# Attention pipeline rework: token-pair layout, second score bank pair, vT with whole 128-column blocks, and new slots for layernorm, softmax and quantization

A Trainium2 kernel in raw Bass for eight cores, reviewed for correctness before it was run.

## The reference

~~~python
import numpy as np
import jax
import jax.numpy as jnp
def _softmax(x, axis=-1):
    return jax.nn.softmax(x, axis=axis)
def _gelu(x):
    return jax.nn.gelu(x, approximate=True)
def _silu(x):
    return jax.nn.silu(x)
def _sigmoid(x):
    return jax.nn.sigmoid(x)
def _layernorm(x, axis=-1, eps=1e-5):
    m = jnp.mean(x, axis=axis, keepdims=True)
    v = jnp.var(x, axis=axis, keepdims=True)
    return (x - m) / jnp.sqrt(v + eps)
def _scatter_add(tgt, idx, src, axis=0):
    return tgt.at[idx].add(src)
def _segment_sum(src, seg, n):
    return jax.ops.segment_sum(src, seg, n)
kernel_name = 'mk_seq_preln_d1_jaxref_1024_ae75c6'
def setup_inputs(seed: int = 0):
    np.random.seed(seed)
    _w = jnp.asarray
    def _L0_attn_setup():
        import jax, jax.numpy as jnp
        import numpy as np
        N_HEADS = 16
        SCALE = 8.0
        key = jax.random.key(seed)
        k1, k2, k3, k4 = jax.random.split(key, 4)
        b, n, d_model, inner = (8, 2048, 1024, 1024)
        x = jax.random.normal(k1, (b, n, d_model), dtype=jnp.float32)
        Wqkv = jax.random.normal(k2, (3 * inner, d_model), dtype=jnp.float32) * (1.0 / np.sqrt(d_model))
        Wproj = jax.random.normal(k3, (d_model, inner), dtype=jnp.float32) * (1.0 / np.sqrt(inner))
        bproj = jax.random.normal(k4, (d_model,), dtype=jnp.float32) * 0.01
        return {'x': x, 'Wqkv': Wqkv, 'Wproj': Wproj, 'bproj': bproj}
    _L0_attn_in = _L0_attn_setup()
    def _L0_ffn_setup():
        import jax, jax.numpy as jnp
        import numpy as np
        HIDDEN = 1024
        INNER = 4096
        def _weight_quant(w):
            scale = 1.0 / jnp.clip(jnp.mean(jnp.abs(w)), 1e-05)
            wq = jnp.clip(jnp.round(w * scale), -1.0, 1.0) / scale
            return w + jax.lax.stop_gradient(wq - w)
        def _act_quant(x):
            scale = 127.0 / jnp.clip(jnp.max(jnp.abs(x), axis=-1, keepdims=True), 1e-05)
            xq = jnp.clip(jnp.round(x * scale), -128.0, 127.0) / scale
            return x + jax.lax.stop_gradient(xq - x)
        def _bitlinear(x, w):
            return jnp.einsum('bsi,oi->bso', _act_quant(x), _weight_quant(w))
        key = jax.random.key(seed)
        k0, k1, k2, k3 = jax.random.split(key, 4)
        x = jax.random.normal(k0, (4, 2048, HIDDEN), dtype=jnp.float32)
        w_gate = jax.random.normal(k1, (INNER, HIDDEN), dtype=jnp.float32) / np.sqrt(HIDDEN)
        w_up = jax.random.normal(k2, (INNER, HIDDEN), dtype=jnp.float32) / np.sqrt(HIDDEN)
        w_down = jax.random.normal(k3, (HIDDEN, INNER), dtype=jnp.float32) / np.sqrt(INNER)
        return {'x': x, 'w_gate': w_gate, 'w_up': w_up, 'w_down': w_down}
    _L0_ffn_in = _L0_ffn_setup()
    _d = {
        "L0_attn_x": _L0_attn_in["x"],
        "L0_attn_Wqkv": _L0_attn_in["Wqkv"],
        "L0_attn_Wproj": _L0_attn_in["Wproj"],
        "L0_attn_bproj": _L0_attn_in["bproj"],
        "L0_ffn_w_gate": _L0_ffn_in["w_gate"],
        "L0_ffn_w_up": _L0_ffn_in["w_up"],
        "L0_ffn_w_down": _L0_ffn_in["w_down"],
    }
    _x0 = _d["L0_attn_x"]
    _d["L0_attn_x"] = jax.random.normal(jax.random.fold_in(jax.random.key(seed), 1), (32, 2048, 1024), dtype=_x0.dtype)
    del _x0
    return _d
def reference(L0_attn_x, L0_attn_Wqkv, L0_attn_Wproj, L0_attn_bproj, L0_ffn_w_gate, L0_ffn_w_up, L0_ffn_w_down):
    def _L0_attn_ref(x, Wqkv, Wproj, bproj):
        import jax, jax.numpy as jnp
        import numpy as np
        N_HEADS = 16
        SCALE = 8.0
        b, n, _ = x.shape
        qkv = jnp.einsum('bnm,fm->bnf', x, Wqkv)
        qkv = qkv.reshape(b, n, N_HEADS, -1)
        dh = qkv.shape[3] // 3
        q, k, v = (qkv[..., :dh], qkv[..., dh:2 * dh], qkv[..., 2 * dh:])
        scores = jnp.einsum('bnhd,bngd->bnhg', q, k) / SCALE
        attn = jax.nn.softmax(scores, axis=-1)
        out = jnp.einsum('bnhg,bngd->bnhd', attn, v)
        out = out.reshape(b, n, -1)
        return jnp.einsum('bni,mi->bnm', out, Wproj) + bproj
    def _L0_ffn_ref(x, w_gate, w_up, w_down):
        import jax, jax.numpy as jnp
        import numpy as np
        HIDDEN = 1024
        INNER = 4096
        def _weight_quant(w):
            scale = 1.0 / jnp.clip(jnp.mean(jnp.abs(w)), 1e-05)
            wq = jnp.clip(jnp.round(w * scale), -1.0, 1.0) / scale
            return w + jax.lax.stop_gradient(wq - w)
        def _act_quant(x):
            scale = 127.0 / jnp.clip(jnp.max(jnp.abs(x), axis=-1, keepdims=True), 1e-05)
            xq = jnp.clip(jnp.round(x * scale), -128.0, 127.0) / scale
            return x + jax.lax.stop_gradient(xq - x)
        def _bitlinear(x, w):
            return jnp.einsum('bsi,oi->bso', _act_quant(x), _weight_quant(w))
        gate = jax.nn.silu(_bitlinear(x, w_gate))
        up = _bitlinear(x, w_up)
        return _bitlinear(gate * up, w_down)
    x = L0_attn_x
    x = x + _L0_attn_ref(_layernorm(x, axis=-1), L0_attn_Wqkv, L0_attn_Wproj, L0_attn_bproj)
    x = x + _L0_ffn_ref(_layernorm(x, axis=-1), L0_ffn_w_gate, L0_ffn_w_up, L0_ffn_w_down)
    return x
~~~

## The kernel before

This version passed the check below.

Parts that the change does not touch are left out, as marked.

~~~python
import numpy as np
import ml_dtypes
import concourse.bass as bass
import concourse.mybir as mybir
from concourse.bass_utils import run_bass_kernel_spmd
from contextlib import ExitStack
F32 = mybir.dt.float32
BF16 = mybir.dt.bfloat16
FP8 = mybir.dt.float8e4
ALU = mybir.AluOpType
AF = mybir.ActivationFunctionType
AX = mybir.AxisListType
MAGIC = float(np.float32(1.5 * 2.0 ** 23))
NEG = -30080.0
EPS = 1e-5
D = 1024
FI = 4096
TOK = 512
NSUB = 4
NQ = 96
N_CORES = 8
AV_SLOT = {4: (0, 0), 6: (1, 0), 9: (0, 1), 11: (1, 1)}
AVEV_SLOT = {5: (0, 0), 7: (1, 0), 10: (0, 1), 12: (1, 1)}
PROJ_SLOT = {8: (0, 0), 10: (0, 1), 13: (1, 0), 15: (1, 1)}
PEV_SLOT = {9: (0, 0), 11: (0, 1), 14: (1, 0), 16: (1, 1)}
XNT_SLOT = {17: (0,), 18: (1,), 19: (2,), 20: (3,), 21: (4, 5), 22: (6, 7)}
STAT_SLOT = {2: 0, 3: 1, 4: 2, 5: 3}
APPLY_SLOT = {9: 0, 11: 1, 13: 2, 15: 3}
SCORE_SLOT = {17: (0, 0), 18: (0, 1), 20: (1, 0), 21: (1, 1)}
SUM_SLOTS = (0, 1, 3, 4, 6, 7, 9, 10, 12, 13, 15, 16, 18, 19, 21, 22)
QUANT_SLOTS = (3, 6, 7, 8, 10, 12, 13, 14, 15, 16, 17)
def _consts():
    ident = np.eye(128, dtype=ml_dtypes.bfloat16)
    r = np.arange(128) % 2
    c = np.arange(512) % 2
    mask = np.where(r[:, None] == c[None, :], 0.0, NEG).astype(ml_dtypes.bfloat16)
    ones = np.ones((128, 128), dtype=np.float32)
    first = np.zeros((128, 128), dtype=ml_dtypes.bfloat16)
    first[[0, 64]] = 1.0
    return ident, mask, ones, first
def build_nc(nt):
    n_tok = nt * TOK
    ntot = nt * NSUB
    n0 = 1 if nt >= 4 else 0
    n1 = n0 + max(1, (6 * nt) // 16)
    np1 = -(-NQ // (n1 - n0))
    np2 = -(-NQ // (nt - n1))
    nc = bass.Bass("TRN2", target_bir_lowering=False)
    x_h = nc.dram_tensor("x", [n_tok, D], F32, kind="ExternalInput").ap()
    wqkvT_h = nc.dram_tensor("wqkvT", [D, 3 * D], F32, kind="ExternalInput").ap()
    wprojT_h = nc.dram_tensor("wprojT", [D, D], F32, kind="ExternalInput").ap()
    bproj_h = nc.dram_tensor("bproj", [1, D], F32, kind="ExternalInput").ap()
    wgT_h = nc.dram_tensor("wgT", [D, FI], F32, kind="ExternalInput").ap()
    wuT_h = nc.dram_tensor("wuT", [D, FI], F32, kind="ExternalInput").ap()
    wdT_h = nc.dram_tensor("wdT", [FI, D], F32, kind="ExternalInput").ap()
    out_h = nc.dram_tensor("out", [n_tok, D], F32, kind="ExternalOutput").ap()
    xnew_h = nc.dram_tensor("xnew_scr", [n_tok, D], F32).ap()
    wgq_h = nc.dram_tensor("wgq_scr", [8, 128, FI], FP8).ap()
    wuq_h = nc.dram_tensor("wuq_scr", [8, 128, FI], FP8).ap()
    wdq_h = nc.dram_tensor("wdq_scr", [128, 32 * D], FP8).ap()
# ... lines 61 to 65 left out
    def quant_src(p, stage):
        if p < 64:
            w = wgT_h if p < 32 else wuT_h
            m, qd = (p % 32) // 4, p % 4
            return stage[:], w[m * 128:(m + 1) * 128, qd * 1024:(qd + 1) * 1024]
        k = p - 64
        return stage[:], wdT_h[k * 128:(k + 1) * 128, :]
    def quant_dst(p, q8):
        if p < 64:
            w = wgq_h if p < 32 else wuq_h
            m, qd = (p % 32) // 4, p % 4
            return (w[qd * 2:qd * 2 + 2, :, m * 512:(m + 1) * 512].rearrange("c p f -> p c f"),
                    q8[:].rearrange("p (c f) -> p c f", c=2))
        k = p - 64
        return wdq_h[:, k * 1024:(k + 1) * 1024], q8[:]
    def pair(pr, j, b):
        return (b % 2) * 64 + pr * 32 + (b // 2) * 16 + j
    def slot_pieces(it, c, npi, first, slots):
        base = (it - first) * npi
        return [base + q for q in range(npi) if slots[q * len(slots) // npi] == c and base + q < NQ]
    with ExitStack() as ctx:
        e = ctx.enter_context
        c_id = e(nc.sbuf_tensor("c_id", [128, 128], BF16))
        c_ones = e(nc.sbuf_tensor("c_ones", [128, 128], F32))
        c_first = e(nc.sbuf_tensor("c_first", [128, 128], BF16))
        c_nhalf = e(nc.sbuf_tensor("c_nhalf", [128, 4], F32))
        nthr = e(nc.sbuf_tensor("nthr", [128, 4], F32))
        thr = e(nc.sbuf_tensor("thr", [128, 4], F32))
        wm127 = e(nc.sbuf_tensor("wm127", [128, 4], F32))
        acc_sb = e(nc.sbuf_tensor("acc_sb", [128, NQ], F32))
        gam = e(nc.sbuf_tensor("gam", [128, 64], F32))
        agm = e(nc.sbuf_tensor("agm", [128, 4], F32))
        lns = e(nc.sbuf_tensor("lns", [128, 64], F32))
        smx = e(nc.sbuf_tensor("smx", [128, 128], F32))
        ln2 = e(nc.sbuf_tensor("ln2", [128, 96], F32))
        P = [e(nc.psum_tensor(f"pb{i}", [128, 512], F32)) for i in range(8)]
        sem_names = [
            "s_const", "s_bias", "s_wp", "s_wp2", *[f"s_wq{j}" for j in range(6)],
            *[f"s_xl{s}" for s in range(NSUB)], *[f"s_xr{s}" for s in range(NSUB)], *[f"s_xo{s}" for s in range(NSUB)],
            "s_stg0", "s_stg1", "s_qo0", "s_qo1",
            *[f"s_wg{c}" for c in range(8)], *[f"s_wu{c}" for c in range(8)],
# ... lines 107 to 113 left out
        SM = {n: e(nc.semaphore(n)) for n in sem_names}
        AB = (nc.sbuf_base + 31) // 32 * 32
        KB = 1024
# ... lines 117 to 136 left out
        q8 = [at(f"q8_{i}", [128, D], FP8, 191 * KB + KB * i) for i in range(2)]
        c_mask = at("c_mask", [128, 512], BF16, 190 * KB)
        c_bias = at("c_bias", [128, D], BF16, 201 * KB)
        wg_sb = [at(f"wg{c}", [128, FI], FP8, 4 * KB * c) for c in range(8)]
# ... lines 141 to 147 left out
        xq_fm = [at(f"xq_fm{i}", [128, D], BF16, 160 * KB + 2 * KB * i) for i in range(2)]
        xnb = [at(f"xnb{i}", [128, D], F32, 164 * KB + 4 * KB * i) for i in range(5)]
        outb = [at(f"outb{i}", [128, D], F32, 184 * KB + 4 * KB * i) for i in range(2)]
        xc = at("xc", [128, D], F32, 197 * KB)
        xc_0 = at("xc_0", [128, D], F32, 144 * KB)
        xq_tm_0 = at("xq_tm_0", [128, D], BF16, 148 * KB)
        PG, PU, PD, PT = [P[0], P[1]], [P[2], P[3]], [P[4], P[5]], [P[6], P[7]]
        block = e(nc.Block())
        def sync_body(sync):
            def load_ln(t, s):
                r = t * TOK + s * 128
                if t >= 1:
                    sync.wait_ge(SM["v_xn"], 4 * (t - 1) + s + 1)
# ... lines 161 to 170 left out
            def load_xn(k):
                if k >= 5:
                    sync.wait_ge(SM["v_o"], 2 * (k - 4))
                elif k >= 3:
                    sync.wait_ge(SM["v_pT"], 4 * nt)
                else:
                    sync.wait_ge(SM["v_xn"], 4 * nt)
                sync.wait_ge(SM[f"s_xo{k % NSUB}"], 16 * (k // NSUB + 1))
                sync.dma_start(out=xnb[k % 5][:], in_=xnew_h[k * 128:(k + 1) * 128, :]).then_inc(SM[f"s_xb{k % 5}"], 16)
            load_ln(0, 0)
            sync.dma_start(out=c_id[:], in_=ident_h).then_inc(SM["s_const"], 16)
            sync.dma_start(out=c_mask[:], in_=mask_h).then_inc(SM["s_const"], 16)
            sync.dma_start(out=c_ones[:], in_=ones_h).then_inc(SM["s_const"], 16)
            sync.dma_start(out=c_first[:], in_=first_h).then_inc(SM["s_const"], 16)
            for s in range(1, NSUB):
                load_ln(0, s)
            for it in range(nt + 1):
                for c in range(24):
# ... lines 189 to 202 left out
                    if it == nt and c == 0:
                        for p in range(2):
                            sync.wait_ge(SM[f"s_qo{p}"], 16 * (NQ // 2))
                        sync.wait_ge(SM["t_qkv"], 24 * nt)
                        sync.wait_ge(SM["t_S"], 2 * nt)
# ... lines 208 to 231 left out
        def gpsimd_body(g):
            def stage_load(n):
                dst, src = quant_src(n % NQ, stage[n % 2])
                g.dma_start(out=dst, in_=src).then_inc(SM[f"s_stg{n % 2}"], 16)
            def quant_store(p):
                g.wait_ge(SM["v_q"], p + 1)
                dst, src = quant_dst(p, q8[p % 2])
                g.dma_start(out=dst, in_=src).then_inc(SM[f"s_qo{p % 2}"], 16)
                if p + 2 < NQ:
                    stage_load(NQ + p + 2)
            def load_wqkv(j):
                g.dma_start(out=wqkv[:].rearrange("p (m f) -> p m f", m=8)[:, :, j * 512:(j + 1) * 512],
                            in_=wqkvT_h.rearrange("(m p) f -> p m f", p=128)[:, :, j * 512:(j + 1) * 512]
                            ).then_inc(SM[f"s_wq{j}"], 16)
            def rstd(t):
                L = 32 * (t % 2)
                g.wait_ge(SM["v_st1"], t + 1)
                g.tensor_tensor(lns[:, L + 12:L + 16], lns[:, L + 8:L + 12], c_nhalf[:], ALU.pow).then_inc(SM["g_rs1"], 1)
            g.memset(c_nhalf[:], -0.5)
            g.memset(c_bias[:], 0.0).then_inc(SM["g_zero"], 1)
            g.drain()
            load_wqkv(0)
            rstd(0)
            for j in range(1, 6):
                if j == 5 and nt > 1:
                    rstd(1)
                load_wqkv(j)
            g.dma_start(out=wproj[0:64, :].rearrange("d (h f) -> d h f", h=16),
                        in_=wprojT_h.rearrange("(h d) f -> d h f", d=64)).then_inc(SM["s_wp"], 16)
# ... lines 261 to 265 left out
            def rstd_ffn(k):
                L = 48 * (k % 2)
                g.wait_ge(SM["v_st2"], k + 1)
                g.tensor_tensor(ln2[:, L + 3:L + 4], ln2[:, L + 2:L + 3], c_nhalf[:, 0:1], ALU.pow).then_inc(SM["g_rs"], 1)
            for it in range(nt + 1):
                for c in range(24):
                    if n0 <= it < n1:
                        for p in slot_pieces(it, c, np1, n0, SUM_SLOTS):
                            g.wait_ge(SM["a_abs"], p + 1)
                            stage_load(p + 2)
                    if n1 <= it < nt:
                        for p in slot_pieces(it, c, np2, n1, QUANT_SLOTS):
                            quant_store(p)
                    if 1 <= it and it + 1 < nt and c == 7:
                        rstd(it + 1)
                    if it == nt - 1 and c == 5:
                        rstd_ffn(0)
            for k in range(1, ntot):
                rstd_ffn(k)
        def tensor_body(t):
            def xnT(tt, g):
                s, qq = g // 2, g % 2
                bank = P[4 + g % 2]
                t.wait_ge(SM["v_xn"], 4 * tt + s + 1)
                if tt >= 2 and g < 2:
                    t.wait_ge(SM["v_pe"], 8 * (tt - 1))
                if tt * 8 + g >= 2:
                    t.wait_ge(SM["a_xnT"], 8 * tt + g - 1)
                for kk in range(4):
                    mc = qq * 4 + kk
                    ins = t.matmul(bank[:, kk * 128:(kk + 1) * 128], xn_tm[s][:, mc * 128:(mc + 1) * 128], c_id[:],
                                   start=True, stop=True)
                ins.then_inc(SM["t_xnT"], 1)
            def qkv(it, c):
                n = 24 * it + c
# ... lines 301 to 305 left out
                if n >= 2:
                    t.wait_ge(SM["a_qkv"], n - 1)
                for hh in range(2):
                    col = c * 128 + hh * 64
                    for m in range(8):
                        w = wqkv[:, m * 3072 + col:m * 3072 + col + 64]
                        xf = xn_fm[it % 2]
                        t.matmul(bank[0:64, hh * 256:(hh + 1) * 256], w, xf[:, m * 512:m * 512 + 256],
                                 start=(m == 0), stop=(m == 7))
                        ins = t.matmul(bank[64:128, hh * 256:(hh + 1) * 256], w, xf[:, m * 512 + 256:(m + 1) * 512],
                                       start=(m == 0), stop=(m == 7))
                ins.then_inc(SM["t_qkv"], 1)
            def scores(it, pr, jh):
                if jh == 0:
                    if pr == 0:
                        t.wait_ge(SM["a_qkv"], 24 * it + 16)
                    if it + pr >= 1:
                        t.wait_ge(SM["v_s1"], 4 * it + 2 * pr)
                    for half in range(2):
                        t.matmul(P[2 + half][:], c_id[:], c_mask[:], start=True, stop=False)
                for j in range(8 * jh, 8 * jh + 8):
                    for b in range(4):
                        for half in range(2):
                            cs = slice(pair(pr, j, b) * 32, pair(pr, j, b) * 32 + 32)
                            rows = slice(64 * half, 64 * half + 64)
                            ins = t.matmul(P[2 + half][32 * b:32 * b + 32, j * 32:(j + 1) * 32],
                                           q_sb[rows, cs], k_sb[rows, cs], start=False, stop=(j == 15))
                if jh == 1:
                    ins.then_inc(SM["t_S"], 1)
            def vT(a, g):
                if g == 0:
                    t.wait_ge(SM["a_qkv"], 24 * (a + 1))
                    if a + 1 < nt:
                        t.wait_ge(SM["a_xnT"], 8 * (a + 2))
                    else:
                        t.wait_ge(SM["a_xq"], 2)
                if g >= 2:
                    t.wait_ge(SM["a_Vt"], 8 * a + g - 1)
                for i in range(4):
                    for b in range(4):
                        u = pair(g // 4, 4 * (g % 4) + i, b)
                        ins = t.matmul(P[4 + g % 2][32 * b:32 * b + 32, i * 128:(i + 1) * 128],
                                       v_sb[:, u * 32:u * 32 + 32], c_id[:], start=True, stop=True)
                ins.then_inc(SM["t_Vt"], 1)
            def av(a, pr, half):
                n = 4 * a + 2 * half + pr
                if a + 1 == n1 and half == 0 and pr == 0:
                    t.wait_ge(SM["v_scale"], 1)
                t.wait_ge(SM["v_pT"], 4 * a + 2 * pr + half + 1)
                t.wait_ge(SM["a_Vt"], 8 * a + 4 * pr + 4)
                if n >= 1:
                    t.wait_ge(SM["a_AV"], n)
                    t.wait_ge(SM["v_AV"], n)
                for j in range(16):
                    for b in range(4):
                        rows = slice(32 * b, 32 * b + 32)
                        col = (pr * 16 + j) * 128 + half * 64
                        o3 = P[6 + b // 2][64 * (b % 2):64 * (b % 2) + 64, :].rearrange("p (h t) -> p h t", h=16)
                        ins = t.matmul(o3[:, :, 2 * j:2 * j + 2],
                                       v_th[rows, col:col + 64], pT[2 * pr + half][rows, j * 32:(j + 1) * 32],
                                       start=True, stop=True)
                ins.then_inc(SM["t_AV"], 1)
            def proj(a, half, pc):
                if a == 0 and half == 0 and pc == 0:
# ... lines 370 to 376 left out
                if pc == 0:
                    t.wait_ge(SM["a_AV"], 4 * a + 2 * half + 2)
                    t.wait_ge(SM["v_AV"], 4 * a + 2 * half + 2)
                for h in range(16):
                    for bp in range(2):
                        rows = slice(64 * bp, 64 * bp + 64)
                        t.matmul(P[4 + bp][:], attn_fm[half][rows, h * 128:(h + 1) * 128],
                                 wproj[rows, h * 1024 + pc * 512:h * 1024 + (pc + 1) * 512],
                                 start=(h == 0), stop=False)
                for bp in range(2):
                    rows = slice(64 * bp, 64 * bp + 64)
                    ins = t.matmul(P[4 + bp][:], c_first[rows, :], c_bias[rows, pc * 512:(pc + 1) * 512],
                                   start=False, stop=True)
                ins.then_inc(SM["t_pj"], 1)
            def xqT(k, b):
                t.wait_ge(SM["v_xq"], k + 1)
                if k >= 2:
                    t.wait_ge(SM["a_hq"], 8 * (k - 2) + 7 + b)
                elif k == 1:
                    t.wait_ge(SM["a_AV"], 4 * nt)
                    t.wait_ge(SM["v_AV"], 4 * nt)
                else:
                    t.wait_ge(SM["v_pe"], 8 * (nt - 1))
                bank = PT[b] if k >= 1 else P[4 + b]
                xt = xq_tm[k % 2] if k >= 1 else xq_tm_0
                for kk in range(4):
                    j = b * 4 + kk
                    ins = t.matmul(bank[:, kk * 128:(kk + 1) * 128],
                                   xt[:, j * 128:(j + 1) * 128], c_id[:], start=True, stop=True)
                ins.then_inc(SM["t_xqT"], 1)
            def hqT(k, b):
                t.wait_ge(SM["v_hq"], 4 * k + b // 2 + 1)
# ... lines 409 to 414 left out
                for kk in range(4):
                    j = b * 4 + kk
                    ins = t.matmul(PT[b % 2][:, kk * 128:(kk + 1) * 128],
                                   hq_tm[:, j * 128:(j + 1) * 128], c_id[:], start=True, stop=True)
                ins.then_inc(SM["t_hqT"], 1)
            def gate(k, pc):
                jg = k * 8 + pc
# ... lines 422 to 428 left out
                for m in range(8):
                    ins = t.matmul(PG[jg % 2][:], xq_fm[k % 2][:, m * 128:(m + 1) * 128],
                                   wg_sb[pc][:, m * 512:(m + 1) * 512], start=(m == 0), stop=(m == 7))
                ins.then_inc(SM["t_g"], 1)
            def up(k, pc):
                jg = k * 8 + pc
                if k == 0:
                    t.wait_ge(SM[f"s_wu{pc}"], 16)
                    t.wait_ge(SM["v_s1"], 4 * nt)
                if jg >= 2:
                    t.wait_ge(SM["v_m"], jg - 1)
                for m in range(8):
                    ins = t.matmul(PU[jg % 2][:], xq_fm[k % 2][:, m * 128:(m + 1) * 128],
                                   wu_sb[pc][:, m * 512:(m + 1) * 512], start=(m == 0), stop=(m == 7))
                ins.then_inc(SM["t_u"], 1)
            def down(k, pc):
                pcd, q = pc // 4, pc % 4
# ... lines 446 to 453 left out
                for m in range(8 * q, 8 * q + 8):
                    ins = t.matmul(PD[pcd][:], hq_fm[k % 2][:, m * 128:(m + 1) * 128],
                                   wd_sb[q][:, (m - 8 * q) * 1024 + pcd * 512:(m - 8 * q) * 1024 + (pcd + 1) * 512],
                                   start=(m == 0), stop=(m == 31))
                if q == 3:
                    ins.then_inc(SM["t_d"], 1)
            t.wait_ge(SM["s_const"], 64)
            for g in range(8):
                xnT(0, g)
            for it in range(nt):
                for c in range(24):
                    qkv(it, c)
                    if it == n1 and c == 0:
                        t.wait_ge(SM["a_abs"], NQ)
                        if it >= 2:
                            t.wait_ge(SM["a_AV"], 4 * (it - 1))
                        t.matmul(P[6][:, 0:NQ], c_ones[:], acc_sb[:], start=True, stop=True).then_inc(SM["t_sum"], 1)
                    if it >= 1 and c < 4:
                        vT(it - 1, 2 * c)
                        vT(it - 1, 2 * c + 1)
                    if it >= 1 and c in AV_SLOT:
                        av(it - 1, *AV_SLOT[c])
                    if it >= 1 and c in PROJ_SLOT:
                        proj(it - 1, *PROJ_SLOT[c])
                    if c in SCORE_SLOT:
                        scores(it, *SCORE_SLOT[c])
                    if it + 1 < nt and c in XNT_SLOT:
                        for g in XNT_SLOT[c]:
# ... lines 482 to 526 left out
        def scalar_body(sc):
            def xnT_ev(tt, g):
                s, qq = g // 2, g % 2
                sc.wait_ge(SM["t_xnT"], 8 * tt + g + 1)
                dst = xn_fm[tt % 2][:].rearrange("p (m t) -> p m t", m=8)[:, qq * 4:qq * 4 + 4, s * 128:(s + 1) * 128]
                sc.copy(dst, P[4 + g % 2][:].rearrange("p (m t) -> p m t", m=4)).then_inc(SM["a_xnT"], 1)
            def qkv_ev(it, c):
                sc.wait_ge(SM["t_qkv"], 24 * it + c + 1)
                if it >= 1 and c == 0:
                    sc.wait_ge(SM["t_S"], 2 * it)
                if it >= 1 and c == 16:
                    sc.wait_ge(SM["t_Vt"], 8 * it)
                h = 2 * (c % 8)
                src = P[c % 2][:].rearrange("p (hh u t) -> p u hh t", hh=2, t=2)
                dst = [q_sb, k_sb, v_sb][c // 8][:].rearrange("p (u h t) -> p u h t", h=16, t=2)[:, :, h:h + 2, :]
                if c < 8:
                    ins = sc.mul(dst, src, 0.125)
                else:
                    ins = sc.copy(dst, src)
                ins.then_inc(SM["a_qkv"], 1)
            def vT_ev(a, g):
                sc.wait_ge(SM["t_Vt"], 8 * a + g + 1)
                if a >= 1 and g == 0:
                    sc.wait_ge(SM["t_AV"], 4 * a)
                sc.copy(v_th[:, g * 512:(g + 1) * 512], P[4 + g % 2][:]).then_inc(SM["a_Vt"], 1)
            def expo(it, pr, half):
                sc.wait_ge(SM["v_s1"], 4 * it + 2 * pr + half + 1)
                sc.activation(sm[2 * pr + half][:], sm[2 * pr + half][:], AF.Exp).then_inc(SM["a_exp"], 1)
            def av_ev(a, pr, half):
                sc.wait_ge(SM["t_AV"], 4 * a + 2 * half + pr + 1)
                if a >= 1 and pr == 0:
                    sc.wait_ge(SM["t_pj"], 4 * (a - 1) + 2 * half + 2)
                dst = attn_fm[half][:].rearrange("p (h pr bh w) -> p pr bh h w", h=16, pr=2, bh=2)[:, pr, 0, :, :]
                sc.copy(dst, P[6][:].rearrange("p (h w) -> p h w", h=16)).then_inc(SM["a_AV"], 1)
            def abs_sum(p):
                sc.wait_ge(SM[f"s_stg{p % 2}"], 16 * (p // 2 + 1))
                sc.activation(stage[p % 2][:], stage[p % 2][:], AF.Abs, accum_out=acc_sb[:, p:p + 1]).then_inc(SM["a_abs"], 1)
            def xq_ev(k, b):
                sc.wait_ge(SM["t_xqT"], 2 * k + b + 1)
# ... lines 566 to 569 left out
            def hq_ev(k, b):
                sc.wait_ge(SM["t_hqT"], 8 * k + b + 1)
                if k == 0 and b == 0:
                    for s in range(NSUB):
                        sc.wait_ge(SM[f"s_xo{s}"], 16 * nt)
                if k >= 2:
# ... lines 576 to 586 left out
            for it in range(nt):
                for c in range(24):
                    qkv_ev(it, c)
                    if it >= 1 and c < 4:
                        vT_ev(it - 1, 2 * c)
                        vT_ev(it - 1, 2 * c + 1)
                    if it >= 1 and c in AV_SLOT:
                        av_ev(it - 1, *AV_SLOT[c])
                    if c in (19, 20):
                        expo(it, 0, c - 19)
                    if c in (22, 23):
                        expo(it, 1, c - 22)
                    if it + 1 < nt and c in XNT_SLOT:
                        for g in XNT_SLOT[c]:
                            xnT_ev(it + 1, g)
                    if n0 <= it < n1:
                        for p in slot_pieces(it, c, np1, n0, SUM_SLOTS):
                            abs_sum(p)
                    if it == nt - 1 and c in (17, 18):
                        xq_ev(0, c - 17)
            a = nt - 1
            for g in range(8):
                vT_ev(a, g)
            for pc in range(8):
                if pc < 4:
                    av_ev(a, pc % 2, pc // 2)
                silu(0, pc)
            xq_ev(1, 0)
            xq_ev(1, 1)
            for k in range(1, ntot + 1):
# ... lines 617 to 625 left out
        def vector_body(v):
            TS = v.tensor_scalar
            TT = v.tensor_tensor
            STT = v.scalar_tensor_tensor
            def stats(tt, s):
                L = 32 * (tt % 2)
                v.wait_ge(SM[f"s_xl{s}"], 16 * (tt + 1))
                v.bn_stats(ln2[:, 12 * s:12 * s + 6], x_ln[s][:, 0:512])
                v.bn_stats(ln2[:, 12 * s + 6:12 * s + 12], x_ln[s][:, 512:1024])
                v.drain()
                v.bn_aggr(lns[:, L + 2 * s:L + 2 * s + 2], ln2[:, 12 * s:12 * s + 12])
                if s == NSUB - 1:
                    v.drain()
                    TS(lns[:, L + 8:L + 12].rearrange("p s -> p s ()"),
                       lns[:, L:L + 8].rearrange("p (s k) -> p s k", k=2)[:, :, 1:2],
                       EPS, None, ALU.add).then_inc(SM["v_st1"], 1)
            def apply(tt, s):
                L = 32 * (tt % 2)
                if s == 0:
                    v.wait_ge(SM["g_rs1"], tt + 1)
                if tt >= 1:
                    v.wait_ge(SM["t_xnT"], 8 * (tt - 1) + 2 * s + 2)
                TS(xn_tm[s][:], x_ln[s][:], lns[:, L + 2 * s:L + 2 * s + 1], lns[:, L + 12 + s:L + 13 + s],
                   ALU.subtract, ALU.mult).then_inc(SM["v_xn"], 1)
            def soft1(it, pr, half):
                i = 2 * pr + half
                S3 = P[2 + half][:].rearrange("p (j k) -> p j k", j=16)
                mx = smx[:, 32 * i:32 * i + 16]
                v.wait_ge(SM["t_S"], 2 * it + pr + 1)
                v.reduce_max(mx, S3, axis=AX.X, negate=True)
                v.drain()
                TT(sm[i][:].rearrange("p (j k) -> p j k", j=16), S3,
                   mx.rearrange("p j -> p j ()").broadcast_to([128, 16, 32]), ALU.add).then_inc(SM["v_s1"], 1)
            def soft2(it, pr, half):
                i = 2 * pr + half
                E3 = sm[i][:].rearrange("p (j k) -> p j k", j=16)
                su = smx[:, 32 * i + 16:32 * i + 32]
                v.wait_ge(SM["a_exp"], 4 * it + i + 1)
                v.reduce_sum(su, E3, axis=AX.X)
                v.drain()
                v.reciprocal(su, su)
                v.drain()
                TT(p_sb[:].rearrange("p (j k) -> p j k", j=16), E3,
                   su.rearrange("p j -> p j ()").broadcast_to([128, 16, 32]), ALU.mult)
                if it >= 1:
                    v.wait_ge(SM["t_AV"], 4 * (it - 1) + 2 * half + pr + 1)
                v.drain()
                v.transpose(pT[i][:], p_sb[:]).then_inc(SM["v_pT"], 1)
            def av_ev(a, pr, half):
                v.wait_ge(SM["t_AV"], 4 * a + 2 * half + pr + 1)
                if a >= 1 and pr == 0:
                    v.wait_ge(SM["t_pj"], 4 * (a - 1) + 2 * half + 2)
                dst = attn_fm[half][:].rearrange("p (h pr bh w) -> p pr bh h w", h=16, pr=2, bh=2)[:, pr, 1, :, :]
                v.tensor_copy(dst, P[7][:].rearrange("p (h w) -> p h w", h=16)).then_inc(SM["v_AV"], 1)
            def pj_ev(a, half, pc):
                v.wait_ge(SM["t_pj"], 4 * a + 2 * half + pc + 1)
                for bp in range(2):
                    v.wait_ge(SM[f"s_xr{2 * half + bp}"], 16 * (a + 1))
                for bp in range(2):
                    xs = x_res[2 * half + bp][:, pc * 512:(pc + 1) * 512]
                    TT(xs, P[4 + bp][:], xs, ALU.add).then_inc(SM["v_pe"], 1)
            def scales():
                v.wait_ge(SM["t_sum"], 1)
                v.reduce_sum(thr[:, 0:3], P[6][:, 0:NQ].rearrange("p (w n) -> p w n", w=3), axis=AX.X)
                v.drain()
                TS(wm127[:, 0:3], thr[:, 0:3], 1.0 / (D * FI), 1e-5, ALU.mult, ALU.max)
                v.drain()
                TS(thr[:, 0:3], wm127[:, 0:3], 0.5, None, ALU.mult)
                TS(nthr[:, 0:3], wm127[:, 0:3], -0.5, None, ALU.mult).then_inc(SM["v_scale"], 1)
                v.drain()
                TS(wm127[:, 0:2], wm127[:, 0:2], 1.0 / 127.0, None, ALU.mult)
            def quantize(p):
                n, w = NQ + p, p // 32
                st = stage[n % 2]
                v.wait_ge(SM[f"s_stg{n % 2}"], 16 * (n // 2 + 1))
                TS(neg8[:], st[:], nthr[:, w:w + 1], None, ALU.is_lt, saturate=False)
                if p >= 2:
                    v.wait_ge(SM[f"s_qo{p % 2}"], 16 * (p // 2))
                v.drain()
                STT(q8[p % 2][:], st[:], thr[:, w:w + 1], neg8[:], ALU.is_gt, ALU.subtract,
                    saturate=False).then_inc(SM["v_q"], 1)
                v.drain()
            def ln_stats(k):
                L = 48 * (k % 2)
# ... lines 710 to 715 left out
                v.drain()
                TS(ln2[:, L + 2:L + 3], ln2[:, L + 1:L + 2], EPS, None, ALU.add).then_inc(SM["v_st2"], 1)
                TS((xc if k >= 1 else xc_0)[:], xs[:], ln2[:, L + 0:L + 1], None, ALU.subtract)
            def act_quant(k):
                L = 48 * (k % 2)
# ... lines 721 to 737 left out
                v.drain()
                TS(xt[:], xk[:], MAGIC, None, ALU.subtract).then_inc(SM["v_xq"], 1)
            def h_mul(k, pc):
                jg = k * 8 + pc
                L = 48 * (k % 2)
# ... lines 743 to 749 left out
            def h_scale(k):
                L = 48 * (k % 2)
# ... lines 752 to 754 left out
                TS(ln2[:, L + 41:L + 42], ln2[:, L + 40:L + 41], 1e-5, 1.0 / 127.0, ALU.max, ALU.mult)
                v.drain()
                v.reciprocal(ln2[:, L + 42:L + 43], ln2[:, L + 41:L + 42])
                TT(gam[:, k:k + 1], ln2[:, L + 41:L + 42], wm127[:, 2:3], ALU.mult)
                v.drain()
            def h_quant(k, q):
                L = 48 * (k % 2)
                ms = m_sb[k % 2][:, q * 1024:(q + 1) * 1024]
                TS(ms, ms, ln2[:, L + 42:L + 43], MAGIC, ALU.mult, ALU.add)
                if k == 0 and q == 0:
                    for s in range(NSUB):
                        v.wait_ge(SM[f"s_xo{s}"], 16 * nt)
                if k >= 1:
                    v.wait_ge(SM["t_hqT"], 8 * k)
                v.drain()
                TS(hq_tm[:, q * 1024:(q + 1) * 1024], ms, MAGIC, None, ALU.subtract).then_inc(SM["v_hq"], 1)
            def out_ev(k, pcd):
                v.wait_ge(SM["t_d"], 2 * k + pcd + 1)
                if k >= 2 and pcd == 0:
                    v.wait_ge(SM[f"s_out{k % 2}"], 16 * (k // 2))
                STT(outb[k % 2][:, pcd * 512:(pcd + 1) * 512], PD[pcd][:], gam[:, k:k + 1],
                    xnb[k % 5][:, pcd * 512:(pcd + 1) * 512], ALU.mult, ALU.add).then_inc(SM["v_o"], 1)
            for s in range(NSUB):
                stats(0, s)
            for s in range(NSUB):
                apply(0, s)
            for it in range(nt):
                for c in range(24):
                    if it >= 1 and c < 2:
                        soft2(it - 1, 1, c)
                    if it == n1 and c == 0:
                        scales()
                    if it >= 1 and c in AVEV_SLOT:
                        av_ev(it - 1, *AVEV_SLOT[c])
                    if it + 1 < nt and c in STAT_SLOT:
                        stats(it + 1, STAT_SLOT[c])
                    if it >= 1 and c in PEV_SLOT:
                        pj_ev(it - 1, *PEV_SLOT[c])
                    if it + 1 < nt and c in APPLY_SLOT:
                        apply(it + 1, APPLY_SLOT[c])
                    if c in (18, 19):
                        soft1(it, 0, c - 18)
                    if c == 21:
                        soft1(it, 1, 0)
                        soft1(it, 1, 1)
                    if c in (22, 23):
                        soft2(it, 0, c - 22)
                    if n1 <= it:
                        for p in slot_pieces(it, c, np2, n1, QUANT_SLOTS):
                            quantize(p)
                    if it == nt - 1 and c == 4:
                        v.wait_ge(SM["t_xnT"], 8 * nt)
                        ln_stats(0)
                    if it == nt - 1 and c == 9:
                        act_quant(0)
            a = nt - 1
            soft2(a, 1, 0)
            soft2(a, 1, 1)
            for pc in range(8):
                if pc < 4:
                    av_ev(a, pc % 2, pc // 2)
                h_mul(0, pc)
                if 1 <= pc <= 4:
# ... lines 818 to 851 left out
def kernel(L0_attn_x, L0_attn_Wqkv, L0_attn_Wproj, L0_attn_bproj,
           L0_ffn_w_gate, L0_ffn_w_up, L0_ffn_w_down):
    x = np.ascontiguousarray(np.asarray(L0_attn_x, dtype=np.float32))
    B, N, _ = x.shape
# ... lines 856 to 874 left out
~~~

## The change

The change gives the two score groups of a tile separate PSUM bank pairs, `PS = [[P[2], P[3]], [P[6], P[7]]]`, and spreads the score matmuls over eight slots so that they interleave more evenly with the QKV projection. Softmax of the second group moves into the next tile's first slots. Q, K and V are stored as `(w b h t)`, so that one 128-column matmul replaces four 32-column ones in `vT`; the AV output and `attn_fm` views follow that token order. The weight-scale sum moves to `P[5]`, and the first tile's layernorm is pipelined per 128-token subtile.

~~~diff
--- before.py
+++ after.py
@@ -23,13 +23,13 @@
 AVEV_SLOT = {5: (0, 0), 7: (1, 0), 10: (0, 1), 12: (1, 1)}
 PROJ_SLOT = {8: (0, 0), 10: (0, 1), 13: (1, 0), 15: (1, 1)}
 PEV_SLOT = {9: (0, 0), 11: (0, 1), 14: (1, 0), 16: (1, 1)}
 XNT_SLOT = {17: (0,), 18: (1,), 19: (2,), 20: (3,), 21: (4, 5), 22: (6, 7)}
-STAT_SLOT = {2: 0, 3: 1, 4: 2, 5: 3}
-APPLY_SLOT = {9: 0, 11: 1, 13: 2, 15: 3}
-SCORE_SLOT = {17: (0, 0), 18: (0, 1), 20: (1, 0), 21: (1, 1)}
+STAT_SLOT = {5: 0, 7: 1, 8: 2, 9: 3}
+APPLY_SLOT = {11: 0, 13: 1, 14: 2, 15: 3}
+SCORE_SLOT = {16: (0, 0), 17: (0, 1), 18: (0, 2), 19: (0, 3), 20: (1, 0), 21: (1, 1), 22: (1, 2), 23: (1, 3)}
 SUM_SLOTS = (0, 1, 3, 4, 6, 7, 9, 10, 12, 13, 15, 16, 18, 19, 21, 22)
-QUANT_SLOTS = (3, 6, 7, 8, 10, 12, 13, 14, 15, 16, 17)
+QUANT_SLOTS = (1, 4, 6, 8, 10, 12, 13, 15, 16, 18, 19)
 def _consts():
     ident = np.eye(128, dtype=ml_dtypes.bfloat16)
     r = np.arange(128) % 2
     c = np.arange(512) % 2
@@ -77,10 +77,8 @@
             return (w[qd * 2:qd * 2 + 2, :, m * 512:(m + 1) * 512].rearrange("c p f -> p c f"),
                     q8[:].rearrange("p (c f) -> p c f", c=2))
         k = p - 64
         return wdq_h[:, k * 1024:(k + 1) * 1024], q8[:]
-    def pair(pr, j, b):
-        return (b % 2) * 64 + pr * 32 + (b // 2) * 16 + j
     def slot_pieces(it, c, npi, first, slots):
         base = (it - first) * npi
         return [base + q for q in range(npi) if slots[q * len(slots) // npi] == c and base + q < NQ]
     with ExitStack() as ctx:
@@ -150,8 +148,9 @@
         outb = [at(f"outb{i}", [128, D], F32, 184 * KB + 4 * KB * i) for i in range(2)]
         xc = at("xc", [128, D], F32, 197 * KB)
         xc_0 = at("xc_0", [128, D], F32, 144 * KB)
         xq_tm_0 = at("xq_tm_0", [128, D], BF16, 148 * KB)
+        PS = [[P[2], P[3]], [P[6], P[7]]]
         PG, PU, PD, PT = [P[0], P[1]], [P[2], P[3]], [P[4], P[5]], [P[6], P[7]]
         block = e(nc.Block())
         def sync_body(sync):
             def load_ln(t, s):
@@ -244,15 +243,19 @@
                             in_=wqkvT_h.rearrange("(m p) f -> p m f", p=128)[:, :, j * 512:(j + 1) * 512]
                             ).then_inc(SM[f"s_wq{j}"], 16)
             def rstd(t):
                 L = 32 * (t % 2)
-                g.wait_ge(SM["v_st1"], t + 1)
+                g.wait_ge(SM["v_st1"], NSUB + t)
                 g.tensor_tensor(lns[:, L + 12:L + 16], lns[:, L + 8:L + 12], c_nhalf[:], ALU.pow).then_inc(SM["g_rs1"], 1)
+            def rstd_first(s):
+                g.wait_ge(SM["v_st1"], s + 1)
+                g.tensor_tensor(lns[:, 12 + s:13 + s], lns[:, 8 + s:9 + s], c_nhalf[:, 0:1], ALU.pow).then_inc(SM["g_rs1"], 1)
             g.memset(c_nhalf[:], -0.5)
             g.memset(c_bias[:], 0.0).then_inc(SM["g_zero"], 1)
             g.drain()
             load_wqkv(0)
-            rstd(0)
+            for s in range(NSUB):
+                rstd_first(s)
             for j in range(1, 6):
                 if j == 5 and nt > 1:
                     rstd(1)
                 load_wqkv(j)
@@ -275,9 +278,9 @@
                             stage_load(p + 2)
                     if n1 <= it < nt:
                         for p in slot_pieces(it, c, np2, n1, QUANT_SLOTS):
                             quant_store(p)
-                    if 1 <= it and it + 1 < nt and c == 7:
+                    if 1 <= it and it + 1 < nt and c == 9:
                         rstd(it + 1)
                     if it == nt - 1 and c == 5:
                         rstd_ffn(0)
             for k in range(1, ntot):
@@ -314,24 +317,28 @@
                                  start=(m == 0), stop=(m == 7))
                         ins = t.matmul(bank[64:128, hh * 256:(hh + 1) * 256], w, xf[:, m * 512 + 256:(m + 1) * 512],
                                        start=(m == 0), stop=(m == 7))
                 ins.then_inc(SM["t_qkv"], 1)
-            def scores(it, pr, jh):
-                if jh == 0:
+            def scores(it, pr, qd):
+                if qd == 0:
                     if pr == 0:
                         t.wait_ge(SM["a_qkv"], 24 * it + 16)
-                    if it + pr >= 1:
-                        t.wait_ge(SM["v_s1"], 4 * it + 2 * pr)
+                        if it >= 1:
+                            t.wait_ge(SM["v_s1"], 4 * it - 2)
+                    elif it >= 1:
+                        t.wait_ge(SM["a_AV"], 4 * it)
+                        t.wait_ge(SM["v_AV"], 4 * it)
                     for half in range(2):
-                        t.matmul(P[2 + half][:], c_id[:], c_mask[:], start=True, stop=False)
-                for j in range(8 * jh, 8 * jh + 8):
+                        t.matmul(PS[pr][half][:], c_id[:], c_mask[:], start=True, stop=False)
+                for j in range(4 * qd, 4 * qd + 4):
                     for b in range(4):
                         for half in range(2):
-                            cs = slice(pair(pr, j, b) * 32, pair(pr, j, b) * 32 + 32)
+                            col = ((pr * 16 + j) * 4 + b) * 32
+                            cs = slice(col, col + 32)
                             rows = slice(64 * half, 64 * half + 64)
-                            ins = t.matmul(P[2 + half][32 * b:32 * b + 32, j * 32:(j + 1) * 32],
+                            ins = t.matmul(PS[pr][half][32 * b:32 * b + 32, j * 32:(j + 1) * 32],
                                            q_sb[rows, cs], k_sb[rows, cs], start=False, stop=(j == 15))
-                if jh == 1:
+                if qd == 3:
                     ins.then_inc(SM["t_S"], 1)
             def vT(a, g):
                 if g == 0:
                     t.wait_ge(SM["a_qkv"], 24 * (a + 1))
@@ -340,18 +347,19 @@
                     else:
                         t.wait_ge(SM["a_xq"], 2)
                 if g >= 2:
                     t.wait_ge(SM["a_Vt"], 8 * a + g - 1)
+                if g == 1 and a + 1 == n1:
+                    t.wait_ge(SM["v_scale"], 1)
                 for i in range(4):
-                    for b in range(4):
-                        u = pair(g // 4, 4 * (g % 4) + i, b)
-                        ins = t.matmul(P[4 + g % 2][32 * b:32 * b + 32, i * 128:(i + 1) * 128],
-                                       v_sb[:, u * 32:u * 32 + 32], c_id[:], start=True, stop=True)
+                    wj = 4 * g + i
+                    ins = t.matmul(P[4 + g % 2][:, i * 128:(i + 1) * 128], v_sb[:, wj * 128:(wj + 1) * 128], c_id[:],
+                                   start=True, stop=True)
                 ins.then_inc(SM["t_Vt"], 1)
             def av(a, pr, half):
                 n = 4 * a + 2 * half + pr
-                if a + 1 == n1 and half == 0 and pr == 0:
-                    t.wait_ge(SM["v_scale"], 1)
+                if half == 0 and pr == 0:
+                    t.wait_ge(SM["v_s1"], 4 * (a + 1))
                 t.wait_ge(SM["v_pT"], 4 * a + 2 * pr + half + 1)
                 t.wait_ge(SM["a_Vt"], 8 * a + 4 * pr + 4)
                 if n >= 1:
                     t.wait_ge(SM["a_AV"], n)
@@ -359,9 +367,9 @@
                 for j in range(16):
                     for b in range(4):
                         rows = slice(32 * b, 32 * b + 32)
                         col = (pr * 16 + j) * 128 + half * 64
-                        o3 = P[6 + b // 2][64 * (b % 2):64 * (b % 2) + 64, :].rearrange("p (h t) -> p h t", h=16)
+                        o3 = P[6 + b % 2][64 * (b // 2):64 * (b // 2) + 64, :].rearrange("p (h t) -> p h t", h=16)
                         ins = t.matmul(o3[:, :, 2 * j:2 * j + 2],
                                        v_th[rows, col:col + 64], pT[2 * pr + half][rows, j * 32:(j + 1) * 32],
                                        start=True, stop=True)
                 ins.then_inc(SM["t_AV"], 1)
@@ -464,11 +472,9 @@
                 for c in range(24):
                     qkv(it, c)
                     if it == n1 and c == 0:
                         t.wait_ge(SM["a_abs"], NQ)
-                        if it >= 2:
-                            t.wait_ge(SM["a_AV"], 4 * (it - 1))
-                        t.matmul(P[6][:, 0:NQ], c_ones[:], acc_sb[:], start=True, stop=True).then_inc(SM["t_sum"], 1)
+                        t.matmul(P[5][:, 0:NQ], c_ones[:], acc_sb[:], start=True, stop=True).then_inc(SM["t_sum"], 1)
                     if it >= 1 and c < 4:
                         vT(it - 1, 2 * c)
                         vT(it - 1, 2 * c + 1)
                     if it >= 1 and c in AV_SLOT:
@@ -536,10 +542,10 @@
                     sc.wait_ge(SM["t_S"], 2 * it)
                 if it >= 1 and c == 16:
                     sc.wait_ge(SM["t_Vt"], 8 * it)
                 h = 2 * (c % 8)
-                src = P[c % 2][:].rearrange("p (hh u t) -> p u hh t", hh=2, t=2)
-                dst = [q_sb, k_sb, v_sb][c // 8][:].rearrange("p (u h t) -> p u h t", h=16, t=2)[:, :, h:h + 2, :]
+                src = P[c % 2][:].rearrange("p (hh b w t) -> p b w hh t", hh=2, b=4, t=2)
+                dst = [q_sb, k_sb, v_sb][c // 8][:].rearrange("p (w b h t) -> p b w h t", b=4, h=16, t=2)[:, :, :, h:h + 2, :]
                 if c < 8:
                     ins = sc.mul(dst, src, 0.125)
                 else:
                     ins = sc.copy(dst, src)
@@ -555,9 +561,9 @@
             def av_ev(a, pr, half):
                 sc.wait_ge(SM["t_AV"], 4 * a + 2 * half + pr + 1)
                 if a >= 1 and pr == 0:
                     sc.wait_ge(SM["t_pj"], 4 * (a - 1) + 2 * half + 2)
-                dst = attn_fm[half][:].rearrange("p (h pr bh w) -> p pr bh h w", h=16, pr=2, bh=2)[:, pr, 0, :, :]
+                dst = attn_fm[half][:].rearrange("p (h bh pr w) -> p pr bh h w", h=16, pr=2, bh=2)[:, pr, 0, :, :]
                 sc.copy(dst, P[6][:].rearrange("p (h w) -> p h w", h=16)).then_inc(SM["a_AV"], 1)
             def abs_sum(p):
                 sc.wait_ge(SM[f"s_stg{p % 2}"], 16 * (p // 2 + 1))
                 sc.activation(stage[p % 2][:], stage[p % 2][:], AF.Abs, accum_out=acc_sb[:, p:p + 1]).then_inc(SM["a_abs"], 1)
@@ -591,12 +597,12 @@
                         vT_ev(it - 1, 2 * c)
                         vT_ev(it - 1, 2 * c + 1)
                     if it >= 1 and c in AV_SLOT:
                         av_ev(it - 1, *AV_SLOT[c])
-                    if c in (19, 20):
-                        expo(it, 0, c - 19)
-                    if c in (22, 23):
-                        expo(it, 1, c - 22)
+                    if it >= 1 and c in (1, 2):
+                        expo(it - 1, 1, c - 1)
+                    if c in (21, 22):
+                        expo(it, 0, c - 21)
                     if it + 1 < nt and c in XNT_SLOT:
                         for g in XNT_SLOT[c]:
                             xnT_ev(it + 1, g)
                     if n0 <= it < n1:
@@ -606,8 +612,10 @@
                         xq_ev(0, c - 17)
             a = nt - 1
             for g in range(8):
                 vT_ev(a, g)
+                if g in (1, 3):
+                    expo(a, 1, g // 2)
             for pc in range(8):
                 if pc < 4:
                     av_ev(a, pc % 2, pc // 2)
                 silu(0, pc)
@@ -633,24 +641,29 @@
                 v.bn_stats(ln2[:, 12 * s:12 * s + 6], x_ln[s][:, 0:512])
                 v.bn_stats(ln2[:, 12 * s + 6:12 * s + 12], x_ln[s][:, 512:1024])
                 v.drain()
                 v.bn_aggr(lns[:, L + 2 * s:L + 2 * s + 2], ln2[:, 12 * s:12 * s + 12])
-                if s == NSUB - 1:
+                if tt == 0:
+                    v.drain()
+                    TS(lns[:, 8 + s:9 + s], lns[:, 2 * s + 1:2 * s + 2], EPS, None, ALU.add).then_inc(SM["v_st1"], 1)
+                elif s == NSUB - 1:
                     v.drain()
                     TS(lns[:, L + 8:L + 12].rearrange("p s -> p s ()"),
                        lns[:, L:L + 8].rearrange("p (s k) -> p s k", k=2)[:, :, 1:2],
                        EPS, None, ALU.add).then_inc(SM["v_st1"], 1)
             def apply(tt, s):
                 L = 32 * (tt % 2)
-                if s == 0:
-                    v.wait_ge(SM["g_rs1"], tt + 1)
+                if tt == 0:
+                    v.wait_ge(SM["g_rs1"], s + 1)
+                elif s == 0:
+                    v.wait_ge(SM["g_rs1"], NSUB + tt)
                 if tt >= 1:
                     v.wait_ge(SM["t_xnT"], 8 * (tt - 1) + 2 * s + 2)
                 TS(xn_tm[s][:], x_ln[s][:], lns[:, L + 2 * s:L + 2 * s + 1], lns[:, L + 12 + s:L + 13 + s],
                    ALU.subtract, ALU.mult).then_inc(SM["v_xn"], 1)
             def soft1(it, pr, half):
                 i = 2 * pr + half
-                S3 = P[2 + half][:].rearrange("p (j k) -> p j k", j=16)
+                S3 = PS[pr][half][:].rearrange("p (j k) -> p j k", j=16)
                 mx = smx[:, 32 * i:32 * i + 16]
                 v.wait_ge(SM["t_S"], 2 * it + pr + 1)
                 v.reduce_max(mx, S3, axis=AX.X, negate=True)
                 v.drain()
@@ -674,9 +687,9 @@
             def av_ev(a, pr, half):
                 v.wait_ge(SM["t_AV"], 4 * a + 2 * half + pr + 1)
                 if a >= 1 and pr == 0:
                     v.wait_ge(SM["t_pj"], 4 * (a - 1) + 2 * half + 2)
-                dst = attn_fm[half][:].rearrange("p (h pr bh w) -> p pr bh h w", h=16, pr=2, bh=2)[:, pr, 1, :, :]
+                dst = attn_fm[half][:].rearrange("p (h bh pr w) -> p pr bh h w", h=16, pr=2, bh=2)[:, pr, 1, :, :]
                 v.tensor_copy(dst, P[7][:].rearrange("p (h w) -> p h w", h=16)).then_inc(SM["v_AV"], 1)
             def pj_ev(a, half, pc):
                 v.wait_ge(SM["t_pj"], 4 * a + 2 * half + pc + 1)
                 for bp in range(2):
@@ -685,9 +698,9 @@
                     xs = x_res[2 * half + bp][:, pc * 512:(pc + 1) * 512]
                     TT(xs, P[4 + bp][:], xs, ALU.add).then_inc(SM["v_pe"], 1)
             def scales():
                 v.wait_ge(SM["t_sum"], 1)
-                v.reduce_sum(thr[:, 0:3], P[6][:, 0:NQ].rearrange("p (w n) -> p w n", w=3), axis=AX.X)
+                v.reduce_sum(thr[:, 0:3], P[5][:, 0:NQ].rearrange("p (w n) -> p w n", w=3), axis=AX.X)
                 v.drain()
                 TS(wm127[:, 0:3], thr[:, 0:3], 1.0 / (D * FI), 1e-5, ALU.mult, ALU.max)
                 v.drain()
                 TS(thr[:, 0:3], wm127[:, 0:3], 0.5, None, ALU.mult)
@@ -773,31 +786,32 @@
                 if k >= 2 and pcd == 0:
                     v.wait_ge(SM[f"s_out{k % 2}"], 16 * (k // 2))
                 STT(outb[k % 2][:, pcd * 512:(pcd + 1) * 512], PD[pcd][:], gam[:, k:k + 1],
                     xnb[k % 5][:, pcd * 512:(pcd + 1) * 512], ALU.mult, ALU.add).then_inc(SM["v_o"], 1)
-            for s in range(NSUB):
+            stats(0, 0)
+            for s in range(1, NSUB):
                 stats(0, s)
-            for s in range(NSUB):
-                apply(0, s)
+                apply(0, s - 1)
+            apply(0, NSUB - 1)
             for it in range(nt):
                 for c in range(24):
-                    if it >= 1 and c < 2:
-                        soft2(it - 1, 1, c)
                     if it == n1 and c == 0:
                         scales()
+                    if it >= 1 and c == 0:
+                        soft1(it - 1, 1, 0)
+                        soft1(it - 1, 1, 1)
+                    if it >= 1 and c in (2, 3):
+                        soft2(it - 1, 1, c - 2)
                     if it >= 1 and c in AVEV_SLOT:
                         av_ev(it - 1, *AVEV_SLOT[c])
                     if it + 1 < nt and c in STAT_SLOT:
                         stats(it + 1, STAT_SLOT[c])
                     if it >= 1 and c in PEV_SLOT:
                         pj_ev(it - 1, *PEV_SLOT[c])
                     if it + 1 < nt and c in APPLY_SLOT:
                         apply(it + 1, APPLY_SLOT[c])
-                    if c in (18, 19):
-                        soft1(it, 0, c - 18)
-                    if c == 21:
-                        soft1(it, 1, 0)
-                        soft1(it, 1, 1)
+                    if c in (20, 21):
+                        soft1(it, 0, c - 20)
                     if c in (22, 23):
                         soft2(it, 0, c - 22)
                     if n1 <= it:
                         for p in slot_pieces(it, c, np2, n1, QUANT_SLOTS):
@@ -807,8 +821,10 @@
                         ln_stats(0)
                     if it == nt - 1 and c == 9:
                         act_quant(0)
             a = nt - 1
+            soft1(a, 1, 0)
+            soft1(a, 1, 1)
             soft2(a, 1, 0)
             soft2(a, 1, 1)
             for pc in range(8):
                 if pc < 4:
~~~

## The check

The check is the build for the chip, then a run in the instruction-level simulator with its race detector on. The run must end, and the outputs must be finite and agree with the reference within bounds. The ways it can end:

A. it passes
B. a data race: two accesses to the same memory (SBUF, PSUM or DRAM) that nothing orders, a PSUM bank conflict among them
C. a semaphore race: a wait that different increments can meet, or an increment or clear that is not ordered with a wait and can change what the wait sees
D. deadlock or hang: instructions wait on each other for ever, whether the build finds the cycle, the simulator stops, or the run times out
E. NaN or inf turns up in an output or on the way
F. wrong values: finite, but they differ from the reference by more than the check allows
G. a read of memory that was never written or still holds another tile's data, or an access out of bounds
H. the build refuses the kernel: no space, an operand or instruction that the hardware rules do not allow, or a check of the builder such as low-precision accumulation
I. the chip stops the program with an error

## The review, before the run

**P[6]/P[7], now shared by group-1 scores and AV.**
- Scores over the previous AV: `scores(it,1,0)` waits `a_AV` and `v_AV >= 4*it`. These are exactly the four evacuations of tile it-1, done by c=12. The scores start at c=20.
- AV over scores: the first AV in issue order is (0,0), and it waits `v_s1 >= 4*(a+1)`. DVE increments `v_s1` in the order (a,0,0), (a,0,1), (a,1,0), (a,1,1), so this covers both group-1 reads.
- Nothing else writes these banks during c=20..23. qkv uses P[0/1], xnT uses P[4/5], and `xqT(0,b)` uses P[4+b]. The mask matmul's accumulation bits therefore survive to qd=3.
- In the tail, `xqT(1)` waits `a_AV` and `v_AV` at 4*nt.

**P[2]/P[3].** Group 0 of tile `it` waits `v_s1 >= 4*it-2`, which is the count after `soft1(it-1,0,1)`. `up` waits for 4*nt. Safe.

**P[5] for the weight sum.**
- `qkv(it,0)` needs the whole of `xn_fm`, so the last xnT evacuation must be done before the sum. That wait is in the lines left out.
- Projection reads of tile it-2 were covered by `v_pe` before xnT.
- The next writer, `vT(n1-1,1)`, waits `v_scale`. DVE runs `scales()` first at c=0 and needs nothing later from ACT or PE. No cycle.

**Layout.**
- Token in half = b*64 + pr*32 + 2j + t. The qkv source `(hh b w t)` and destination `(w b h t)` agree on it, with w = pr*16+j.
- Score column `((pr*16+j)*4+b)*32` matches.
- `vT` block wj puts b*32 + (h,t) on partitions, which AV reads as rows 32b.
- AV writes bank 6+b%2, rows 64*(b//2). The view `(h bh pr w)` gives token (b//2)*128 + (b%2)*64 + pr*32 + w, matching projection subtile 2*half+bp.
- The Trainium skill's "PSUM — Partial Sum Buffer" warns of different row tiles writing one bank and quadrant. Bank 6 takes b=0 and 2 and bank 7 takes b=1 and 3, on separate 64-row halves. Safe.

**Semaphore counts.**
- `v_st1`: four for tile 0, then one per tile. `rstd(t)` waits NSUB+t, which is right.
- `g_rs1` follows the same pattern. `apply(0,s)` waits s+1 and later tiles wait NSUB+tt.
- `t_S` still rises twice per tile, at qd==3. `a_exp` and `v_pT` keep their order 4*it+i+1.

**Deadlock.**
- DVE soft1(it-1,1) at c=0 → ACT expo at c=1,2 → DVE soft2 at c=2,3 → PE AV at c=6. This only moves forward.
- GpSimd `rstd(it+1)` at c=9 needs DVE stats 3 at c=9; apply needs it at c=11. At it=0, `rstd(1)` precedes `load_wqkv(5)`, which PE needs only at c=20.
- Tail: ACT `expo(a,1,·)` after vT_ev 1 and 3 needs DVE soft1, which needs only `t_S = 2*nt`.
- The sync slots are not shown. pj_ev(1,0) now precedes apply 2, so a cycle needs the x_res load of subtiles 2,3 to follow load_ln of subtile 2. That is unlikely.

**Buffer reuse.** `sm[2..3]`, `p_sb` and `pT` keep the same-engine order with drains, and `pT` keeps its `t_AV` wait. `q_sb` is overwritten only after `t_S 2*it`, and `v_sb` after `t_Vt 8*it`. Aliased FFN buffers already had to wait for the tail's soft2.

**Initial layernorm.** Every new tile-0 `TS` on `lns` follows a drain, and `apply` is ordered by `g_rs1`. The `lns` columns that GpSimd and DVE write are disjoint.

**Operand legality, the least trusted place.** `qkv_ev` now has a partition dimension plus four free dimensions on both sides. The Trainium skill's "SBUF — State Buffer" gives a 4-D element layout with partitions separate. Source (b,w) merge and destination (h,t) merge, so each side reduces to three free dimensions. It should build.

**Numerics.** The arithmetic is unchanged; only order and placement moved.

Chances: A 77%, B 5%, C 1%, D 6%, E 1%, F 4%, G 1%, H 4%, I 1%.

Forecast: A.

## The result

The version passed the check. It also gave the right result on a Trainium2 chip.

## Which parts matter

Each of these was run through the same check:

- the change without its part at lines 637 to 678 (from `if s == NSUB - 1:`) of the kernel before: deadlocked ("DeadlockException: Deadlock detected! / simulate(): machine quiescent with 5 timeline(s) still parked — deadlock: /   core 0 I-133: parked on SemWait { wait: SyncWait { sync_type: semaphore, id: 163, ant_name: Some("t_qkv"), wait_mode: sem_ge_imm, wait_value: Some(4), wait_reg: None }, receive_overhead_ns: 0 }")

## Why

**Tile-0 layernorm handshake: the place that a run decides.**
- On the vector engine the new start order is `stats(0, 0)`, `stats(0, 1)`, `apply(0, 0)`, then `stats(0, 2)`, and so on. So `apply(0, 0)` stands before `stats(0, 3)`.
- In the full change, `stats` posts `v_st1` for every subtile under `if tt == 0:`. `rstd_first(s)` waits `s + 1` and posts `g_rs1`, and `apply(0, s)` waits `g_rs1` at `s + 1`. When `apply(0, 0)` waits, the `v_st1` increment that `rstd_first(0)` needs has already been issued.
- The left-out part restores the old `if s == NSUB - 1:`. Tile 0 then posts `v_st1` only in `stats(0, 3)`.
- The vector engine stops earlier, at `apply(0, 0)`, waiting for `g_rs1` of 1. GpSimd stops in `rstd_first(0)`, waiting for `v_st1` of 1. That increment comes later in vector code than the stopped `apply`, so the two hold each other.
- `v_xn` stays 0. PE stops in `xnT(0, 0)`, ahead of every `qkv`, so `t_qkv` stays 0 too.
- The printed waiter, `t_qkv` at 4, is a consequence. It cannot be the scalar engine in `qkv_ev`, which would first have to pass 1, 2 and 3. It must sit in lines left out.

**Later counts.** Tile 0 gives four `v_st1` increments and each later tile one. `rstd(t)` waits `NSUB + t` and `apply(tt, 0)` waits `NSUB + tt`, so tile 1 meets 5 on both. With the old `t + 1`, `rstd(1)` could have passed on tile-0 increments (not run).

**P[6] and P[7], now shared by group-1 scores and AV.**
- `scores(it, 1, 0)` waits `a_AV` and `v_AV` at `4 * it`, the four evacuations of tile it-1.
- In the other direction, `av(a, 0, 0)` waits `v_s1` at `4 * (a + 1)`, which counts both group-1 `soft1` reads.
- Without that wait, AV is still held by `v_pT` at `4 * a + 1`, but that covers group 0 only. AV could then overwrite scores not yet read (not run).

**P[2] and P[3].** Group 0 waits `v_s1` at `4 * it - 2`, the value after `soft1(it-1, 0, 1)`, the last reader of these banks. The old value `4 * it` would also count group 1, which no longer reads them (not run).

**P[5] for the weight sum.** The sum is issued after `qkv(n1, 0)`. The next writer of the bank is `vT(n1-1, 1)`, which waits `v_scale`. `scales()` stands first in the vector engine's slot 0 and waits `t_sum`, which PE issues before that `vT`, so it needs nothing from that `vT`.

**Token layout.** The token within a 256-token half is b*64 + pr*32 + 2j + t everywhere. The `(w b h t)` store, the score column `((pr * 16 + j) * 4 + b) * 32`, the whole 128-column `vT` block, the bank choice `6 + b % 2` and the `(h bh pr w)` view all agree. Changing the view in only one of the two `av_ev` functions would have put tokens in the wrong places (not run).

**What is not settled.** The left-out part also restored the old `g_rs1` waits in `apply` (for `apply(0, 0)` the value is 1 either way), the old `S3` bank in `soft1` and the old view in the vector `av_ev`. The deadlock stopped that run before any of these could show its effect. The bank and layout arguments rest on reading, together with the pass and the right chip result of the whole version. The waits in the left-out sync and `qkv` lines are not visible.

## On a chip

The version gave the right result on a Trainium2 chip, so its output was confirmed there. The Trainium skill's "PSUM — Partial Sum Buffer" says that two engines on one bank and quadrant at once raise an error and mostly give wrong data; chip timing could have exposed a missing wait on P[5], P[6] or P[7], and the result shows no such sign. Nothing shown says how fast the new slots run on the chip.

## The review in hindsight

The forecast of A was right. The steps that carried it were the counts on the shared banks (`v_s1 >= 4*(a+1)` before AV, `a_AV` and `v_AV >= 4*it` before scores) and the line "`v_st1`: four for tile 0, then one per tile", with the matching `g_rs1` waits.

There is one real gap. The deadlock section followed the steady slots, `rstd(1)` and the tail, but not the start-up interleave of `stats(0, s)` and `apply(0, s - 1)`. The left-out part shows that this interleave closes a cycle with GpSimd unless `v_st1` is posted per subtile. The counts were stated correctly, yet the order of the increment against the waiting `apply` was not written out.

The place named least trusted, the free dimensions in `qkv_ev`, was worked out correctly and built without trouble.

## What to carry to other kernels

When a batch of producers followed by a batch of consumers becomes an interleaved loop, check that the producer and every helper engine in between signal early enough for each consumer's wait. Write out the order on the waiting engine and check that any increment of its own that the chain needs stands before its wait; in the run with the part left out, one increment at the end of the producer's batch deadlocked the machine. The waiter that a deadlock message prints may be far downstream, so follow the unmet counts back to the first engine pair that hold each other.
